# Sharing the one-hot build for the small-table lookup between the Vector and Scalar engines, with its semaphores and constants reworked

A Trainium2 kernel in raw Bass, reviewed for correctness before it was run.

## The reference

~~~python
import numpy as np
import jax
import jax.numpy as jnp
def _softmax(x, axis=-1):
    return jax.nn.softmax(x, axis=axis)
def _gelu(x):
    return jax.nn.gelu(x, approximate=True)
def _silu(x):
    return jax.nn.silu(x)
def _sigmoid(x):
    return jax.nn.sigmoid(x)
def _layernorm(x, axis=-1, eps=1e-05):
    m = jnp.mean(x, axis=axis, keepdims=True)
    v = jnp.var(x, axis=axis, keepdims=True)
    return (x - m) / jnp.sqrt(v + eps)
def _scatter_add(tgt, idx, src, axis=0):
    return tgt.at[idx].add(src)
def _segment_sum(src, seg, n):
    return jax.ops.segment_sum(src, seg, n)
kernel_name = 'mk_dlrm_tower_d1_rec_r8_5a7e67'
def setup_inputs(seed: int=0):
    np.random.seed(seed)
    _w = jnp.asarray
    def _rec_inputs():
        import jax
        import jax.numpy as jnp
        _tk = jax.random.key(seed)
        dense_ctx = jax.random.normal(jax.random.fold_in(_tk, 190), (2048, 16), jnp.float32)
        ids = jnp.stack([jax.random.randint(jax.random.fold_in(_tk, 200 + f), (2048,), 0, v, jnp.int32) for f, v in enumerate([1000, 12500, 125000, 1000, 1000, 1000, 1000, 1000, 1250, 125000, 1250, 1250, 12500, 125000, 1250, 125000, 125000, 1000, 1000, 12500, 1250, 1250, 1000, 1250, 12500, 12500, 1000, 1250, 12500, 12500, 125000, 1000])], axis=1)
        tbl_0 = 0.05 * jax.random.normal(jax.random.fold_in(_tk, 500 + 0), (1000, 16), jnp.float32)
        tbl_1 = 0.05 * jax.random.normal(jax.random.fold_in(_tk, 500 + 1), (12500, 16), jnp.float32)
        tbl_2 = 0.05 * jax.random.normal(jax.random.fold_in(_tk, 500 + 2), (125000, 16), jnp.float32)
        tbl_3 = 0.05 * jax.random.normal(jax.random.fold_in(_tk, 500 + 3), (1000, 16), jnp.float32)
        tbl_4 = 0.05 * jax.random.normal(jax.random.fold_in(_tk, 500 + 4), (1000, 16), jnp.float32)
        tbl_5 = 0.05 * jax.random.normal(jax.random.fold_in(_tk, 500 + 5), (1000, 16), jnp.float32)
        tbl_6 = 0.05 * jax.random.normal(jax.random.fold_in(_tk, 500 + 6), (1000, 16), jnp.float32)
        tbl_7 = 0.05 * jax.random.normal(jax.random.fold_in(_tk, 500 + 7), (1000, 16), jnp.float32)
        tbl_8 = 0.05 * jax.random.normal(jax.random.fold_in(_tk, 500 + 8), (1250, 16), jnp.float32)
        tbl_9 = 0.05 * jax.random.normal(jax.random.fold_in(_tk, 500 + 9), (125000, 16), jnp.float32)
        tbl_10 = 0.05 * jax.random.normal(jax.random.fold_in(_tk, 500 + 10), (1250, 16), jnp.float32)
        tbl_11 = 0.05 * jax.random.normal(jax.random.fold_in(_tk, 500 + 11), (1250, 16), jnp.float32)
        tbl_12 = 0.05 * jax.random.normal(jax.random.fold_in(_tk, 500 + 12), (12500, 16), jnp.float32)
        tbl_13 = 0.05 * jax.random.normal(jax.random.fold_in(_tk, 500 + 13), (125000, 16), jnp.float32)
        tbl_14 = 0.05 * jax.random.normal(jax.random.fold_in(_tk, 500 + 14), (1250, 16), jnp.float32)
        tbl_15 = 0.05 * jax.random.normal(jax.random.fold_in(_tk, 500 + 15), (125000, 16), jnp.float32)
        tbl_16 = 0.05 * jax.random.normal(jax.random.fold_in(_tk, 500 + 16), (125000, 16), jnp.float32)
        tbl_17 = 0.05 * jax.random.normal(jax.random.fold_in(_tk, 500 + 17), (1000, 16), jnp.float32)
        tbl_18 = 0.05 * jax.random.normal(jax.random.fold_in(_tk, 500 + 18), (1000, 16), jnp.float32)
        tbl_19 = 0.05 * jax.random.normal(jax.random.fold_in(_tk, 500 + 19), (12500, 16), jnp.float32)
        tbl_20 = 0.05 * jax.random.normal(jax.random.fold_in(_tk, 500 + 20), (1250, 16), jnp.float32)
        tbl_21 = 0.05 * jax.random.normal(jax.random.fold_in(_tk, 500 + 21), (1250, 16), jnp.float32)
        tbl_22 = 0.05 * jax.random.normal(jax.random.fold_in(_tk, 500 + 22), (1000, 16), jnp.float32)
        tbl_23 = 0.05 * jax.random.normal(jax.random.fold_in(_tk, 500 + 23), (1250, 16), jnp.float32)
        tbl_24 = 0.05 * jax.random.normal(jax.random.fold_in(_tk, 500 + 24), (12500, 16), jnp.float32)
        tbl_25 = 0.05 * jax.random.normal(jax.random.fold_in(_tk, 500 + 25), (12500, 16), jnp.float32)
        tbl_26 = 0.05 * jax.random.normal(jax.random.fold_in(_tk, 500 + 26), (1000, 16), jnp.float32)
        tbl_27 = 0.05 * jax.random.normal(jax.random.fold_in(_tk, 500 + 27), (1250, 16), jnp.float32)
        tbl_28 = 0.05 * jax.random.normal(jax.random.fold_in(_tk, 500 + 28), (12500, 16), jnp.float32)
        tbl_29 = 0.05 * jax.random.normal(jax.random.fold_in(_tk, 500 + 29), (12500, 16), jnp.float32)
        tbl_30 = 0.05 * jax.random.normal(jax.random.fold_in(_tk, 500 + 30), (125000, 16), jnp.float32)
        tbl_31 = 0.05 * jax.random.normal(jax.random.fold_in(_tk, 500 + 31), (1000, 16), jnp.float32)
        _rk = jax.random.fold_in(_tk, 7)
        W_top1 = 0.0441942 * jax.random.normal(jax.random.fold_in(_tk, 801), (512, 512), jnp.float32)
        W_top2 = 0.0441942 * jax.random.normal(jax.random.fold_in(_tk, 802), (512, 256), jnp.float32)
        W_top3 = 0.0625 * jax.random.normal(jax.random.fold_in(_tk, 803), (256, 1), jnp.float32)
        b_top1 = jnp.zeros((512,), jnp.float32)
        b_top2 = jnp.zeros((256,), jnp.float32)
        return (dense_ctx, ids, tbl_0, tbl_1, tbl_2, tbl_3, tbl_4, tbl_5, tbl_6, tbl_7, tbl_8, tbl_9, tbl_10, tbl_11, tbl_12, tbl_13, tbl_14, tbl_15, tbl_16, tbl_17, tbl_18, tbl_19, tbl_20, tbl_21, tbl_22, tbl_23, tbl_24, tbl_25, tbl_26, tbl_27, tbl_28, tbl_29, tbl_30, tbl_31, W_top1, b_top1, W_top2, b_top2, W_top3)
    dense_ctx, ids, tbl_0, tbl_1, tbl_2, tbl_3, tbl_4, tbl_5, tbl_6, tbl_7, tbl_8, tbl_9, tbl_10, tbl_11, tbl_12, tbl_13, tbl_14, tbl_15, tbl_16, tbl_17, tbl_18, tbl_19, tbl_20, tbl_21, tbl_22, tbl_23, tbl_24, tbl_25, tbl_26, tbl_27, tbl_28, tbl_29, tbl_30, tbl_31, W_top1, b_top1, W_top2, b_top2, W_top3 = _rec_inputs()
    def _L0_rec_setup():
        import jax, jax.numpy as jnp
        import numpy as np
        def _pair_indices(num_fields: int):
            row, col = ([], [])
            for i in range(num_fields - 1):
                for j in range(i + 1, num_fields):
                    row.append(i)
                    col.append(j)
            return (np.asarray(row, dtype=np.int32), np.asarray(col, dtype=np.int32))
        key = jax.random.key(seed)
        B, F, D = (2048, 32, 16)
        x = jax.random.normal(key, (B, F, D), dtype=jnp.float32)
        return {'x': x}
    _L0_rec_all = _L0_rec_setup()
    _L0_rec_in = {k: v for k, v in _L0_rec_all.items() if k in ()}
    del _L0_rec_all
    return {'dense_ctx': dense_ctx, 'ids': ids, 'tbl_0': tbl_0, 'tbl_1': tbl_1, 'tbl_2': tbl_2, 'tbl_3': tbl_3, 'tbl_4': tbl_4, 'tbl_5': tbl_5, 'tbl_6': tbl_6, 'tbl_7': tbl_7, 'tbl_8': tbl_8, 'tbl_9': tbl_9, 'tbl_10': tbl_10, 'tbl_11': tbl_11, 'tbl_12': tbl_12, 'tbl_13': tbl_13, 'tbl_14': tbl_14, 'tbl_15': tbl_15, 'tbl_16': tbl_16, 'tbl_17': tbl_17, 'tbl_18': tbl_18, 'tbl_19': tbl_19, 'tbl_20': tbl_20, 'tbl_21': tbl_21, 'tbl_22': tbl_22, 'tbl_23': tbl_23, 'tbl_24': tbl_24, 'tbl_25': tbl_25, 'tbl_26': tbl_26, 'tbl_27': tbl_27, 'tbl_28': tbl_28, 'tbl_29': tbl_29, 'tbl_30': tbl_30, 'tbl_31': tbl_31, 'W_top1': W_top1, 'b_top1': b_top1, 'W_top2': W_top2, 'b_top2': b_top2, 'W_top3': W_top3}
def reference(dense_ctx, ids, tbl_0, tbl_1, tbl_2, tbl_3, tbl_4, tbl_5, tbl_6, tbl_7, tbl_8, tbl_9, tbl_10, tbl_11, tbl_12, tbl_13, tbl_14, tbl_15, tbl_16, tbl_17, tbl_18, tbl_19, tbl_20, tbl_21, tbl_22, tbl_23, tbl_24, tbl_25, tbl_26, tbl_27, tbl_28, tbl_29, tbl_30, tbl_31, W_top1, b_top1, W_top2, b_top2, W_top3):
    import jax
    import jax.numpy as jnp
    def _L0_rec_ref(x):
        import jax, jax.numpy as jnp
        import numpy as np
        def _pair_indices(num_fields: int):
            row, col = ([], [])
            for i in range(num_fields - 1):
                for j in range(i + 1, num_fields):
                    row.append(i)
                    col.append(j)
            return (np.asarray(row, dtype=np.int32), np.asarray(col, dtype=np.int32))
        num_fields = x.shape[1]
        row, col = _pair_indices(num_fields)
        return jnp.sum(x[:, row, :] * x[:, col, :], axis=2)
    e = jnp.stack([tbl_0[ids[:, 0]], tbl_1[ids[:, 1]], tbl_2[ids[:, 2]], tbl_3[ids[:, 3]], tbl_4[ids[:, 4]], tbl_5[ids[:, 5]], tbl_6[ids[:, 6]], tbl_7[ids[:, 7]], tbl_8[ids[:, 8]], tbl_9[ids[:, 9]], tbl_10[ids[:, 10]], tbl_11[ids[:, 11]], tbl_12[ids[:, 12]], tbl_13[ids[:, 13]], tbl_14[ids[:, 14]], tbl_15[ids[:, 15]], tbl_16[ids[:, 16]], tbl_17[ids[:, 17]], tbl_18[ids[:, 18]], tbl_19[ids[:, 19]], tbl_20[ids[:, 20]], tbl_21[ids[:, 21]], tbl_22[ids[:, 22]], tbl_23[ids[:, 23]], tbl_24[ids[:, 24]], tbl_25[ids[:, 25]], tbl_26[ids[:, 26]], tbl_27[ids[:, 27]], tbl_28[ids[:, 28]], tbl_29[ids[:, 29]], tbl_30[ids[:, 30]], tbl_31[ids[:, 31]]], axis=1)
    z = _L0_rec_ref(e)
    z = z.reshape(z.shape[0], -1)
    h = jnp.concatenate([z, dense_ctx], axis=1)
    h = jnp.maximum(h @ W_top1 + b_top1, 0.0)
    h = jnp.maximum(h @ W_top2 + b_top2, 0.0)
    y = h @ W_top3
    return y
_drawn_inputs = setup_inputs
def setup_inputs(seed=0):
    import zlib
    import numpy as np
    out = dict(_drawn_inputs(seed))
    spreads = {'b_top1': (0.0, 0.1), 'b_top2': (0.0, 0.1)}
    factors = {'tbl_0': 4.938,
     'tbl_1': 4.823,
     'tbl_2': 4.627,
     'tbl_3': 4.486,
     'tbl_4': 3.969,
     'tbl_5': 5.084,
     'tbl_6': 4.379,
     'tbl_7': 4.032,
     'tbl_8': 4.652,
     'tbl_9': 4.4,
     'tbl_10': 4.424,
     'tbl_11': 4.3,
     'tbl_12': 4.211,
     'tbl_13': 4.053,
     'tbl_14': 4.747,
     'tbl_15': 4.431,
     'tbl_16': 4.121,
     'tbl_17': 4.773,
     'tbl_18': 4.191,
     'tbl_19': 4.4,
     'tbl_20': 4.221,
     'tbl_21': 4.446,
     'tbl_22': 4.568,
     'tbl_23': 4.702,
     'tbl_24': 4.664,
     'tbl_25': 4.218,
     'tbl_26': 4.504,
     'tbl_27': 4.493,
     'tbl_28': 4.703,
     'tbl_29': 4.443,
     'tbl_30': 4.5,
     'tbl_31': 4.818}
    for name, (base, spread) in spreads.items():
        noise = np.random.default_rng([zlib.crc32(name.encode()), seed]).standard_normal(out[name].shape)
        drawn = base * np.exp(spread * noise) if base else spread * noise
        out[name] = jnp.asarray(drawn.astype(out[name].dtype))
    for name, factor in factors.items():
        out[name] = (out[name] * factor).astype(out[name].dtype)
    return out
~~~

## The kernel before

This version passed the check below.

~~~python
P = 128
SPAN = 256
MOST_ROWS = 1280
MOST_SMALL = 19
def field_order(sizes):
    small = sorted((f for f, v in enumerate(sizes) if v <= MOST_ROWS), key=lambda f: (-(-sizes[f] // SPAN), f))
    small = small[:MOST_SMALL]
    return small, [f for f in range(len(sizes)) if f not in small]
def shifted_pairs(fields):
    return [(i, (i + k) % fields) for k in range(1, fields // 2 + 1)
            for i in range(fields if 2 * k < fields else fields // 2)]
def build(nc, dense, ids_flat, ids_small, ids_large, large, tbl, widths, w1, b1, w2, b2, w3, consts, out):
    import concourse.bass as bass
    from concourse import mybir
    from contextlib import ExitStack
    fp32, fp32r, bf16, i32 = mybir.dt.float32, mybir.dt.float32r, mybir.dt.bfloat16, mybir.dt.int32
    ALU, ACT = mybir.AluOpType, mybir.ActivationFunctionType
    B, L = ids_large.shape
    S = len(widths)
    F = S + L
    D = large[0].shape[1]
    DENSE = dense.shape[1]
    H1, H2 = w2.shape
    TILES = B // P
    GT = 4
    GROUPS = TILES // GT
    GB = GT * P
    HB = 2 * P
    HALVES = B // HB
    AHEAD = GT - 1
    KEEP_AHEAD = AHEAD - 1
    NPAIR = F * (F - 1) // 2
    KT1, KT2, KT3 = (NPAIR + DENSE) // P, H1 // P, H2 // P
    WRAP = F // 2
    ROW = F * D
    SHIFTS = P // F
    CAND = sum(widths)
    HIGHS = max(widths) // D
    FEW = min(widths) // D
    N_FEW = sum(w == FEW * D for w in widths)
    COLS_FEW = N_FEW * FEW * D
    OFF = [sum(widths[:f]) for f in range(S)]
    ctx = ExitStack()
    with ctx:
        def sb(name, shape, dt=fp32):
            return ctx.enter_context(nc.sbuf_tensor(name, shape, dt))
        def pb(name, shape):
            return ctx.enter_context(nc.psum_tensor(name, shape, fp32))
        def sem(name):
            return ctx.enter_context(nc.semaphore(name))
        w1_sb = sb("w1_sb", [P, 2, KT1 * H1], fp32r)
        w2_sb = sb("w2_sb", [P, 2, KT2 * H2], fp32r)
        feat = sb("feat", [P, 2, 2, KT1, GB], fp32r)
        h1 = sb("h1", [P, 2, KT2, GB], fp32r)
        h1_whole = [sb(f"h1_whole{s}", [P, GB]) for s in range(2)]
        w3_sb = sb("w3_sb", [P, KT3])
        b1_sb = sb("b1_sb", [P, KT2])
        b2_sb = sb("b2_sb", [P, KT3])
        consts_sb = sb("consts_sb", [P, consts.shape[1]])
        ident = consts_sb[:, 0:P]
        low_no = consts_sb[:, P:P + 2]
        high_no = consts_sb[:, P + 2:P + 2 + HIGHS]
        idx = [sb(f"idx{s}", [P, L], i32) for s in range(GT)]
        emb = [sb(f"emb{s}", [P, (F + WRAP) * D]) for s in range(GT)]
        prod = sb("prod", [P, KT1, P * D])
        h2 = sb("h2", [P, KT3, GB])
        y = sb("y", [1, GB])
        dense_all = sb("dense_all", [P, TILES, DENSE])
        low_b = sb("low_b", [P, S * B // P], bf16)
        ids_s = sb("ids_s", [P, TILES, S], i32)
        mask = sb("mask", [P, TILES * S, HIGHS])
        masked = sb("masked", [P, CAND])
        low_all = sb("low_all", [P, S * HB], bf16)
        onehot = [sb(f"onehot{s}", [P, 2, S * HB], bf16) for s in range(2)]
        parts = sb("parts", [P, 3, 2 * CAND], bf16)
        prod_flat = prod[:, :, :].rearrange("p k c -> p (k c)")
        tbl_sb = prod_flat[:, 0:2 * CAND]
        W1_AT = 2 * P * D
        W2_AT = W1_AT + KT1 * H1
        IDS_AT = W2_AT + KT2 * H2
        w1_whole = prod_flat[:, W1_AT:W2_AT]
        w2_whole = prod_flat[:, W2_AT:IDS_AT]
        ids_f = prod_flat[:, IDS_AT:IDS_AT + S * B // P].bitcast(i32)
        low_dram = nc.dram_tensor("low_dram", (S * B,), bf16).ap()
        cand = pb("cand", [P, 3 * 512])
        pairsT = [pb(f"pairsT{s}", [P, KT1, P]) for s in range(2)]
        dense_ps = [pb(f"dense_ps{s}", [P, GB]) for s in range(2)]
        y_ps = pb("y_ps", [P, GB])
        prep_in = sem("prep_in")
        tbl_in = sem("tbl_in")
        weights_in = sem("weights_in")
        small_in = sem("small_in")
        dense_in = sem("dense_in")
        idx_in = [sem(f"idx_in{s}") for s in range(GT)]
        gathered = [sem(f"gathered{s}") for s in range(GT)]
        low_int = sem("low_int")
        low_ready = sem("low_ready")
        low_stored = sem("low_stored")
        low_in = sem("low_in")
        high_ready = sem("high_ready")
        part_ready = [sem(f"part_ready{k}") for k in range(2)]
        rest_ready = [sem(f"rest_ready{k}") for k in range(2)]
        onehot_ready = sem("onehot_ready")
        cand_ready = sem("cand_ready")
        mask_ready = sem("mask_ready")
        cand_used = sem("cand_used")
        kept = sem("kept")
        wrapped = sem("wrapped")
        multiplied = sem("multiplied")
        prod_used = sem("prod_used")
        tiles_started = sem("tiles_started")
        weight_part = sem("weight_part")
        dense_placed = sem("dense_placed")
        feat_first = sem("feat_first")
        feat_out = sem("feat_out")
        h1_first = sem("h1_first")
        h1_whole_out = sem("h1_whole_out")
        h1_out = sem("h1_out")
        dense_done = sem("dense_done")
        dense_out = sem("dense_out")
        y_done = sem("y_done")
        y_out = sem("y_out")
        stored = sem("stored")
        ND = KT2 + KT3
        block = ctx.enter_context(nc.Block())
        @block.sync
        def _(sp):
            idx_t = ids_large.rearrange("(t p) f -> t p f", p=P)
            sp.dma_start(ids_f, ids_flat).then_inc(prep_in, 16)
            for t in range(1, GT):
                sp.dma_start(idx[t][:, :], idx_t[t, :, :]).then_inc(idx_in[t], 16)
            sp.wait_ge(low_ready, 1)
            sp.dma_start(low_dram.rearrange("(p c) -> p c", p=P), low_b[:, :]).then_inc(low_stored, 16)
            sp.wait_ge(low_stored, 16)
            def load_low(h):
                row = low_dram[h * S * HB:(h + 1) * S * HB]
                sp.dma_start(low_all[:, :], row.partition_broadcast(P)).then_inc(low_in, 16)
            load_low(0)
            sp.dma_start(consts_sb[:, :], consts).then_inc(prep_in, 16)
            sp.dma_start(ids_s[:, :, :], ids_small.rearrange("(t p) f -> p t f", p=P)).then_inc(prep_in, 16)
            sp.dma_start(dense_all[:, :, :], dense.rearrange("(t p) f -> p t f", p=P)).then_inc(dense_in, 16)
            sp.dma_start(w1_whole.rearrange("p (k n) -> p k n", k=KT1),
                         w1.rearrange("(k p) n -> p k n", p=P)).then_inc(weights_in, 16)
            sp.dma_start(w2_whole.rearrange("p (k n) -> p k n", k=KT2),
                         w2.rearrange("(k p) n -> p k n", p=P)).then_inc(weights_in, 16)
            sp.dma_start(w3_sb[:, :], w3).then_inc(small_in, 16)
            sp.dma_start(b1_sb[:, :], b1).then_inc(small_in, 16)
            sp.dma_start(b2_sb[:, :], b2).then_inc(small_in, 16)
            for h in range(1, HALVES):
                sp.wait_ge(onehot_ready, 2 * h)
                load_low(h)
                for t in (2 * h, 2 * h + 1):
                    if t >= GT:
                        sp.wait_ge(gathered[t % GT], t // GT * 16 * L)
                        sp.dma_start(idx[t % GT][:, :], idx_t[t, :, :]).then_inc(idx_in[t % GT], 16)
            out_g = out.rearrange("(g b) o -> g o b", g=GROUPS)
            for g in range(GROUPS):
                sp.wait_ge(y_out, g + 1)
                sp.dma_start(out_g[g, :, :], y[:, :]).then_inc(stored, 16)
            sp.wait_ge(stored, GROUPS * 16 + 16)
        @block.gpsimd
        def _(pool):
            def gather(g, q):
                pool.wait_ge(multiplied, g * (GT * KT1) + KT1 * (q + 1))
                pool.wait_ge(idx_in[q], g * 16 + 16)
                pool.sem_inc(tiles_started, 1)
                for f in range(L):
                    nc.gpsimd.indirect_dma_start(
                        out=emb[q][:, (S + f) * D:(S + f + 1) * D], out_offset=None, in_=large[f],
                        in_offset=bass.IndirectOffsetOnAxis(ap=idx[q][:, f:f + 1], axis=0),
                    ).then_inc(gathered[q], 16)
            gather(0, 0)
            pool.wait_ge(weight_part, 2)
            for w, whole in ((w1_sb, w1_whole), (w2_sb, w2_whole)):
                nc.gpsimd.tensor_tensor(w[:, 1, :], whole, w[:, 0, :].bitcast(fp32), ALU.subtract).then_inc(weight_part, 1)
            for q in range(1, GT):
                gather(0, q)
            with pool.Fori(1, GROUPS) as g:
                for q in range(GT):
                    gather(g, q)
        def window(t, first, step, count, size):
            a = t[:, :]
            return bass.AP(a.tensor, a.offset + first, [list(a.ap[0]), [step, count], [1, size]])
        @block.vector
        def _(dve):
            dve.sem_inc(multiplied, GT * KT1)
            dve.wait_ge(prep_in, 16)
            nc.vector.tensor_single_scalar(ids_f, ids_f, SPAN - 1, ALU.bitwise_and).then_inc(low_int, 1)
            dve.wait_ge(low_int, 1)
            nc.vector.tensor_copy(low_b[:, :], ids_f).then_inc(low_ready, 1)
            def make_onehot(half, s):
                dve.wait_ge(low_in, half * 16 + 16)
                for k in range(2):
                    nc.vector.tensor_single_scalar(onehot[s][:, k, :], low_all[:, :], low_no[:, k:k + 1],
                                                   ALU.is_equal).then_inc(onehot_ready, 1)
            def keep(t, q):
                e = emb[q]
                kinds = [(0, N_FEW, 0, FEW), (N_FEW, S - N_FEW, COLS_FEW, HIGHS)]
                tile_mask = mask[:, :, :].rearrange("p (t f) h -> p t f h", f=S)[:, t, :, :]
                dve.wait_ge(cand_used, t + 2)
                for f0, n, c0, m in kinds:
                    last = nc.vector.tensor_tensor(
                        masked[:, c0:c0 + n * m * D].rearrange("p (f h d) -> p f h d", h=m, d=D),
                        masked[:, c0:c0 + n * m * D].rearrange("p (f h d) -> p f h d", h=m, d=D),
                        tile_mask[:, f0:f0 + n, 0:m].unsqueeze(3).to_broadcast([P, n, m, D]), ALU.mult)
                last.then_inc(mask_ready, 1)
                dve.wait_ge(mask_ready, t + 2)
                for f0, n, c0, m in kinds:
                    last = nc.vector.tensor_reduce(
                        e[:, f0 * D:(f0 + n) * D].rearrange("p (f d) -> p f d", d=D),
                        masked[:, c0:c0 + n * m * D].rearrange("p (f h d) -> p f d h", h=m, d=D),
                        mybir.AxisListType.X, ALU.add)
                last.then_inc(kept, 1)
            def multiply(t, q, k):
                e = emb[q]
                dve.wait_ge(prod_used, t * KT1 + (k + 1))
                first = (k * SHIFTS + 1) * D
                whole = SHIFTS if k < KT1 - 1 else SHIFTS - 1
                last = nc.vector.tensor_tensor(
                    prod[:, k, 0:whole * ROW].rearrange("p (k r) -> p k r", r=ROW),
                    window(e, 0, 0, whole, ROW), window(e, first, D, whole, ROW), ALU.mult)
                if whole < SHIFTS:
                    last = nc.vector.tensor_tensor(prod[:, k, whole * ROW:whole * ROW + ROW // 2],
                                                   e[:, 0:ROW // 2], e[:, ROW // 2:ROW], ALU.mult)
                last.then_inc(multiplied, 1)
            def second_feat(t, g, q):
                dve.wait_ge(feat_first, t + 1)
                at = slice(q * P, (q + 1) * P)
                nc.vector.tensor_tensor(feat[:, 1, :, :, at][:, g % 2, :, :], pairsT[q % 2][:, :, :],
                                        feat[:, 0, :, :, at][:, g % 2, :, :].bitcast(fp32), ALU.subtract).then_inc(feat_out, 1)
            def second_h1(G, n):
                dve.wait_ge(h1_first, G * KT2 + (n + 1))
                nc.vector.tensor_tensor(h1[:, 1, n, :], h1_whole[n % 2][:, :], h1[:, 0, n, :].bitcast(fp32),
                                        ALU.subtract).then_inc(h1_out, 1)
            for k in range(2):
                half = slice(k * CAND, (k + 1) * CAND)
                dve.wait_ge(part_ready[k], 1)
                nc.vector.tensor_tensor(tbl_sb[:, half], tbl_sb[:, half], parts[:, 0, half], ALU.subtract).then_inc(rest_ready[k], 1)
            for k in range(2):
                half = slice(k * CAND, (k + 1) * CAND)
                dve.wait_ge(rest_ready[k], 1)
                dve.wait_ge(part_ready[k], 2)
                nc.vector.tensor_tensor(parts[:, 2, half], tbl_sb[:, half], parts[:, 1, half], ALU.subtract).then_inc(part_ready[k], 1)
            dve.wait_ge(prep_in, 3 * 16)
            make_onehot(0, 0)
            nc.vector.tensor_single_scalar(ids_s[:, :, :], ids_s[:, :, :], SPAN.bit_length() - 1,
                                           ALU.logical_shift_right).then_inc(high_ready, 1)
            dve.wait_ge(high_ready, 1)
            nc.vector.tensor_tensor(
                mask[:, :, :], ids_s[:, :, :].rearrange("p t f -> p (t f)").unsqueeze(2).to_broadcast([P, TILES * S, HIGHS]),
                high_no.unsqueeze(1).to_broadcast([P, TILES * S, HIGHS]), ALU.is_equal).then_inc(mask_ready, 1)
            make_onehot(1, 1)
            dve.wait_ge(mask_ready, 1)
            keep(0, 0)
            def group(g, first, last):
                for q in range(GT):
                    t = g * GT + q
                    dve.wait_ge(wrapped, t + 1)
                    dve.wait_ge(gathered[q], g * (16 * L) + 16 * L)
                    multiply(t, q, 0)
                    multiply(t, q, 1)
                    if q % 2 == 0 and not last:
                        dve.wait_ge(cand_ready, t + 2)
                        make_onehot(g * 2 + (q // 2 + 2), q // 2)
                    if first and q == 0:
                        dve.wait_ge(weight_part, 4)
                    if not first and q == 2:
                        second_h1(g - 1, 0)
                        second_h1(g - 1, 1)
                    multiply(t, q, 2)
                    multiply(t, q, 3)
                    if first and q == 0:
                        nc.vector.memset(prod[:, KT1 - 1, (P - DENSE) * D:P * D], 0.0).then_inc(dense_placed, 1)
                        keep(1, 1)
                    if q:
                        second_feat(t - 1, g, q - 1)
                    elif not first:
                        second_feat(t - 1, g - 1, GT - 1)
                    if not first and q == 2:
                        second_h1(g - 1, 2)
                        second_h1(g - 1, 3)
                    if not (last and q >= 2):
                        keep(t + KEEP_AHEAD, (q + KEEP_AHEAD) % GT)
            group(0, True, False)
            with dve.Fori(1, GROUPS - 1) as g:
                group(g, False, False)
            group(GROUPS - 1, False, True)
            second_feat(TILES - 1, GROUPS - 1, GT - 1)
            for n in range(KT2):
                second_h1(GROUPS - 1, n)
        @block.tensor
        def _(pe):
            pe.sem_inc(prod_used, KT1)
            def look_up(t, q):
                pe.wait_ge(onehot_ready, t + 2 - q % 2)
                pe.wait_ge(cand_used, t + 1)
                s, c = q // 2, (q % 2) * P
                for f in range(S):
                    for k in range(2):
                        for part in range(3):
                            last = nc.tensor.matmul(
                                cand[:, OFF[f]:OFF[f] + widths[f]],
                                onehot[s][:, k, f * HB + c:f * HB + c + P],
                                parts[:, part, k * CAND + OFF[f]:k * CAND + OFF[f] + widths[f]],
                                start=(k == 0 and part == 0), stop=(k == 1 and part == 2))
                last.then_inc(cand_ready, 1)
            def transpose_and_sum(t, q):
                pe.wait_ge(feat_out, t + 1)
                for k in range(KT1):
                    if k == KT1 - 1:
                        pe.wait_ge(dense_placed, t + 2)
                    pe.wait_ge(multiplied, t * KT1 + (GT * KT1 + k + 1))
                    src = prod[:, k, :].rearrange("p (q d) -> p d q", d=D)
                    for d in range(D):
                        last = nc.tensor.matmul(pairsT[q % 2][:, k, :], src[:, d, :], ident, is_transpose=True,
                                                start=(d == 0), stop=(d == D - 1))
                    last.then_inc(prod_used, 1)
            def product(ps, w, x, n, m, kt):
                for k in range(kt):
                    for i, j in ((0, 0), (0, 1), (1, 0)):
                        last = nc.tensor.matmul(ps[:, :], w[:, i, k * n + m * P:k * n + (m + 1) * P], x(j, k),
                                                start=(k + i + j == 0), stop=(k == kt - 1 and i == 1))
                last.then_inc(dense_done, 1)
            def layer_12(G, n):
                pe.wait_ge(dense_out, G * ND + (n + 1))
                if n < KT2:
                    if n == 0:
                        pe.wait_ge(feat_out, G * GT + (GT + 2))
                    product(dense_ps[n % 2], w1_sb, lambda j, k: feat[:, j, :, k, :][:, G % 2, :], H1, n, KT1)
                else:
                    if n == KT2:
                        pe.wait_ge(h1_out, G * KT2 + (KT2 + 2))
                    product(dense_ps[n % 2], w2_sb, lambda j, k: h1[:, j, k, :], H2, n - KT2, KT2)
            def layer_3(G):
                pe.wait_ge(dense_out, G * ND + (ND + 2))
                for k in range(KT3):
                    last = nc.tensor.matmul(y_ps[0:1, :], w3_sb[:, k:k + 1], h2[:, k, :],
                                            start=(k == 0), stop=(k == KT3 - 1))
                last.then_inc(y_done, 1)
            def dense_piece(G, q):
                if q < GT - 1:
                    layer_12(G, 2 * q)
                    layer_12(G, 2 * q + 1)
                else:
                    layer_3(G)
            for k in range(2):
                pe.wait_ge(part_ready[k], 3)
            for t in range(AHEAD):
                look_up(t, t)
            pe.wait_ge(small_in, 3 * 16)
            pe.wait_ge(prep_in, 3 * 16)
            def group(g, first, last):
                for q in range(GT):
                    t = g * GT + q
                    if first and q == 0:
                        transpose_and_sum(t, q)
                        look_up(AHEAD, AHEAD)
                        pe.wait_ge(weight_part, 4)
                        continue
                    if not (last and q):
                        look_up(t + AHEAD, (q + AHEAD) % GT)
                    transpose_and_sum(t, q)
                    if not first:
                        dense_piece(g - 1, q)
            group(0, True, False)
            with pe.Fori(1, GROUPS - 1) as g:
                group(g, False, False)
            group(GROUPS - 1, False, True)
            for q in range(GT):
                dense_piece(GROUPS - 1, q)
        @block.scalar
        def _(act):
            act.sem_inc(feat_out, 2)
            act.sem_inc(cand_used, 1)
            act.sem_inc(dense_out, 2)
            act.sem_inc(h1_out, 2)
            act.sem_inc(stored, 16)
            act.dma_start(idx[0][:, :], ids_large[0:P, :]).then_inc(idx_in[0], 16)
            act.dma_start(tbl_sb, tbl).then_inc(tbl_in, 16)
            act.wait_ge(tbl_in, 16)
            for k in range(2):
                half = slice(k * CAND, (k + 1) * CAND)
                nc.scalar.copy(parts[:, 0, half], tbl_sb[:, half]).then_inc(part_ready[k], 1)
            for k in range(2):
                half = slice(k * CAND, (k + 1) * CAND)
                act.wait_ge(rest_ready[k], 1)
                nc.scalar.copy(parts[:, 1, half], tbl_sb[:, half]).then_inc(part_ready[k], 1)
            act.wait_ge(weights_in, 2 * 16)
            for w, whole in ((w1_sb, w1_whole), (w2_sb, w2_whole)):
                nc.scalar.copy(w[:, 0, :], whole).then_inc(weight_part, 1)
            def store_cand(t):
                if not (isinstance(t, int) and t == 0):
                    act.wait_ge(kept, t)
                act.wait_ge(cand_ready, t + 1)
                nc.scalar.copy(masked[:, :], cand[:, 0:CAND]).then_inc(cand_used, 1)
            def wrap(t, q):
                act.wait_ge(kept, t + 1)
                nc.scalar.copy(emb[q][:, ROW:ROW + WRAP * D], emb[q][:, 0:WRAP * D]).then_inc(wrapped, 1)
            def place_dense(t):
                act.wait_ge(prod_used, t * KT1 + KT1)
                nc.scalar.copy(prod[:, KT1 - 1, (P - DENSE) * D:P * D].rearrange("p (f d) -> p f d", d=D)[:, :, 0],
                               dense_all[:, t, :]).then_inc(dense_placed, 1)
            def first_feat(t, g, q):
                act.wait_ge(prod_used, t * KT1 + 2 * KT1)
                nc.scalar.copy(feat[:, 0, :, :, q * P:(q + 1) * P][:, g % 2, :, :], pairsT[q % 2][:, :, :]
                               ).then_inc(feat_first, 1)
            def dense_piece(G, q):
                if q < GT - 1:
                    for n in (2 * q, 2 * q + 1):
                        act.wait_ge(dense_done, G * ND + (n + 1))
                        if n < KT2:
                            act.wait_ge(h1_out, G * KT2 + (n + 1))
                            nc.scalar.activation(h1_whole[n % 2][:, :], dense_ps[n % 2][:, :], ACT.Relu,
                                                 bias=b1_sb[:, n:n + 1]).then_inc(dense_out, 1)
                            act.wait_ge(dense_out, G * ND + (n + 3))
                            nc.scalar.copy(h1[:, 0, n, :], h1_whole[n % 2][:, :]).then_inc(h1_first, 1)
                        else:
                            m = n - KT2
                            nc.scalar.activation(h2[:, m, :], dense_ps[n % 2][:, :], ACT.Relu,
                                                 bias=b2_sb[:, m:m + 1]).then_inc(dense_out, 1)
                else:
                    act.wait_ge(y_done, G + 1)
                    act.wait_ge(stored, G * 16 + 16)
                    nc.scalar.copy(y[:, :], y_ps[0:1, :]).then_inc(y_out, 1)
            store_cand(0)
            wrap(0, 0)
            store_cand(1)
            act.wait_ge(dense_in, 16)
            def group(g, first, last):
                for q in range(GT):
                    t = g * GT + q
                    if first and q == 0:
                        act.wait_ge(dense_placed, 1)
                    place_dense(t)
                    if first and q == 0:
                        wrap(1, 1)
                        store_cand(2)
                    if not (last and q >= 2):
                        wrap(t + KEEP_AHEAD, (q + KEEP_AHEAD) % GT)
                    if not (last and q):
                        store_cand(t + AHEAD)
                    first_feat(t, g, q)
                    if not first:
                        dense_piece(g - 1, q)
            act.wait_ge(small_in, 3 * 16)
            group(0, True, False)
            with act.Fori(1, GROUPS - 1) as g:
                group(g, False, False)
            group(GROUPS - 1, False, True)
            for q in range(GT):
                dense_piece(GROUPS - 1, q)
def kernel(**inputs):
    import numpy as np
    import concourse.bacc as bacc
    from concourse import mybir
    from concourse.bass_utils import run_bass_kernel_spmd as run
    ids = np.asarray(inputs["ids"])
    B, F = ids.shape
    tables = [np.asarray(inputs[f"tbl_{f}"]) for f in range(F)]
    D = tables[0].shape[1]
    small, large = field_order([t.shape[0] for t in tables])
    order = small + large
    row_of = {}
    for i in range(F - 1):
        for j in range(i + 1, F):
            row_of[i, j] = len(row_of)
    w1 = np.asarray(inputs["W_top1"])
    rows = [row_of[min(order[i], order[j]), max(order[i], order[j])] for i, j in shifted_pairs(F)]
    rows += range(len(rows), w1.shape[0])
    highs = [-(-tables[f].shape[0] // SPAN) for f in small]
    blocks = []
    for f, n in zip(small, highs):
        padded = np.zeros((n * SPAN, D), np.float32)
        padded[:tables[f].shape[0]] = tables[f]
        blocks.append(padded.reshape(n, 2, P, D).transpose(2, 1, 0, 3).reshape(P, 2, n * D))
    tbl = np.concatenate(blocks, axis=2)
    HB = 2 * P
    ids_flat = np.ascontiguousarray(ids[:, small].reshape(B // HB, HB, len(small)).transpose(0, 2, 1)).reshape(P, -1)
    consts = np.zeros((P, P + 2 + max(highs)), np.float32)
    consts[:, :P] = np.eye(P, dtype=np.float32)
    consts[:, P] = np.arange(P)
    consts[:, P + 1] = np.arange(P, 2 * P)
    consts[:, P + 2:] = np.arange(max(highs))
    b1, b2, w3 = (np.asarray(inputs[k]) for k in ("b_top1", "b_top2", "W_top3"))
    host = {
        "dense": np.asarray(inputs["dense_ctx"]),
        "ids_flat": ids_flat,
        "ids_small": np.ascontiguousarray(ids[:, small]),
        "ids_large": np.ascontiguousarray(ids[:, large]),
        "tbl": tbl.reshape(P, -1),
        "w1": np.ascontiguousarray(w1[rows]),
        "b1": np.ascontiguousarray(b1.reshape(-1, P).T),
        "w2": np.asarray(inputs["W_top2"]),
        "b2": np.ascontiguousarray(b2.reshape(-1, P).T),
        "w3": np.ascontiguousarray(w3.reshape(-1, P).T),
        "consts": consts,
    }
    names = list(host)
    for f in large:
        host[f"tbl_{f}"] = tables[f]
    nc = bacc.Bacc("TRN2", target_bir_lowering=False, num_devices=1)
    ap = {k: nc.dram_tensor(f"in_{k}", v.shape, mybir.dt.from_np(v.dtype), kind="ExternalInput").ap()
          for k, v in host.items()}
    out = nc.dram_tensor("out_y", (B, 1), mybir.dt.float32, kind="ExternalOutput").ap()
    build(nc, ap["dense"], ap["ids_flat"], ap["ids_small"], ap["ids_large"], [ap[f"tbl_{f}"] for f in large],
          ap["tbl"], [n * D for n in highs], ap["w1"], ap["b1"], ap["w2"], ap["b2"], ap["w3"], ap["consts"], out)
    r = run(nc, [{f"in_{k}": v for k, v in host.items()}], core_ids=[0])
    return r.results[0]["out_y"]
~~~

## The change

The lookup of the small tables multiplies a one-hot matrix by the table blocks, and the Vector engine used to build both 128-row halves of that matrix for every 256 samples. The change keeps row half 0 on the Vector engine and, from the third batch of samples on, moves row half 1 to the Scalar engine as `Relu(1 - Abs(low - row))`, which is exactly 1 on a match and 0 otherwise. The Scalar work is cut into four instructions placed around `first_feat`. `onehot_ready` becomes one semaphore per row half, and `distance_ready` tells the sync engine when the ids buffer may be refilled.

~~~diff
--- before.py
+++ after.py
@@ -58,9 +58,11 @@
         b2_sb = sb("b2_sb", [P, KT3])
         consts_sb = sb("consts_sb", [P, consts.shape[1]])
         ident = consts_sb[:, 0:P]
         low_no = consts_sb[:, P:P + 2]
-        high_no = consts_sb[:, P + 2:P + 2 + HIGHS]
+        minus_low_no = consts_sb[:, P + 2:P + 3]
+        one = consts_sb[:, P + 3:P + 4]
+        high_no = consts_sb[:, P + 4:P + 4 + HIGHS]
         idx = [sb(f"idx{s}", [P, L], i32) for s in range(GT)]
         emb = [sb(f"emb{s}", [P, (F + WRAP) * D]) for s in range(GT)]
         prod = sb("prod", [P, KT1, P * D])
         h2 = sb("h2", [P, KT3, GB])
@@ -99,9 +101,10 @@
         low_in = sem("low_in")
         high_ready = sem("high_ready")
         part_ready = [sem(f"part_ready{k}") for k in range(2)]
         rest_ready = [sem(f"rest_ready{k}") for k in range(2)]
-        onehot_ready = sem("onehot_ready")
+        onehot_ready = [sem(f"onehot_ready{k}") for k in range(2)]
+        distance_ready = sem("distance_ready")
         cand_ready = sem("cand_ready")
         mask_ready = sem("mask_ready")
         cand_used = sem("cand_used")
         kept = sem("kept")
@@ -121,8 +124,9 @@
         y_done = sem("y_done")
         y_out = sem("y_out")
         stored = sem("stored")
         ND = KT2 + KT3
+        FIELDS_HALF = ((0, S // 2 * HB), (S // 2 * HB, S * HB))
         block = ctx.enter_context(nc.Block())
         @block.sync
         def _(sp):
             idx_t = ids_large.rearrange("(t p) f -> t p f", p=P)
@@ -146,9 +150,13 @@
             sp.dma_start(w3_sb[:, :], w3).then_inc(small_in, 16)
             sp.dma_start(b1_sb[:, :], b1).then_inc(small_in, 16)
             sp.dma_start(b2_sb[:, :], b2).then_inc(small_in, 16)
             for h in range(1, HALVES):
-                sp.wait_ge(onehot_ready, 2 * h)
+                sp.wait_ge(onehot_ready[0], 2 * h)
+                if h <= 2:
+                    sp.wait_ge(onehot_ready[1], 2 * h)
+                else:
+                    sp.wait_ge(distance_ready, 2 * (h - 2))
                 load_low(h)
                 for t in (2 * h, 2 * h + 1):
                     if t >= GT:
                         sp.wait_ge(gathered[t % GT], t // GT * 16 * L)
@@ -187,13 +195,13 @@
             dve.wait_ge(prep_in, 16)
             nc.vector.tensor_single_scalar(ids_f, ids_f, SPAN - 1, ALU.bitwise_and).then_inc(low_int, 1)
             dve.wait_ge(low_int, 1)
             nc.vector.tensor_copy(low_b[:, :], ids_f).then_inc(low_ready, 1)
-            def make_onehot(half, s):
+            def make_onehot(half, s, ks):
                 dve.wait_ge(low_in, half * 16 + 16)
-                for k in range(2):
+                for k in ks:
                     nc.vector.tensor_single_scalar(onehot[s][:, k, :], low_all[:, :], low_no[:, k:k + 1],
-                                                   ALU.is_equal).then_inc(onehot_ready, 1)
+                                                   ALU.is_equal).then_inc(onehot_ready[k], 2)
             def keep(t, q):
                 e = emb[q]
                 kinds = [(0, N_FEW, 0, FEW), (N_FEW, S - N_FEW, COLS_FEW, HIGHS)]
                 tile_mask = mask[:, :, :].rearrange("p (t f) h -> p t f h", f=S)[:, t, :, :]
@@ -241,16 +249,16 @@
                 dve.wait_ge(rest_ready[k], 1)
                 dve.wait_ge(part_ready[k], 2)
                 nc.vector.tensor_tensor(parts[:, 2, half], tbl_sb[:, half], parts[:, 1, half], ALU.subtract).then_inc(part_ready[k], 1)
             dve.wait_ge(prep_in, 3 * 16)
-            make_onehot(0, 0)
+            make_onehot(0, 0, (0, 1))
             nc.vector.tensor_single_scalar(ids_s[:, :, :], ids_s[:, :, :], SPAN.bit_length() - 1,
                                            ALU.logical_shift_right).then_inc(high_ready, 1)
             dve.wait_ge(high_ready, 1)
             nc.vector.tensor_tensor(
                 mask[:, :, :], ids_s[:, :, :].rearrange("p t f -> p (t f)").unsqueeze(2).to_broadcast([P, TILES * S, HIGHS]),
                 high_no.unsqueeze(1).to_broadcast([P, TILES * S, HIGHS]), ALU.is_equal).then_inc(mask_ready, 1)
-            make_onehot(1, 1)
+            make_onehot(1, 1, (0, 1))
             dve.wait_ge(mask_ready, 1)
             keep(0, 0)
             def group(g, first, last):
                 for q in range(GT):
@@ -260,9 +268,9 @@
                     multiply(t, q, 0)
                     multiply(t, q, 1)
                     if q % 2 == 0 and not last:
                         dve.wait_ge(cand_ready, t + 2)
-                        make_onehot(g * 2 + (q // 2 + 2), q // 2)
+                        make_onehot(g * 2 + (q // 2 + 2), q // 2, (0,))
                     if first and q == 0:
                         dve.wait_ge(weight_part, 4)
                     if not first and q == 2:
                         second_h1(g - 1, 0)
@@ -291,9 +299,10 @@
         @block.tensor
         def _(pe):
             pe.sem_inc(prod_used, KT1)
             def look_up(t, q):
-                pe.wait_ge(onehot_ready, t + 2 - q % 2)
+                for k in range(2):
+                    pe.wait_ge(onehot_ready[k], t + 2 - q % 2)
                 pe.wait_ge(cand_used, t + 1)
                 s, c = q // 2, (q % 2) * P
                 for f in range(S):
                     for k in range(2):
@@ -392,8 +401,19 @@
                 if not (isinstance(t, int) and t == 0):
                     act.wait_ge(kept, t)
                 act.wait_ge(cand_ready, t + 1)
                 nc.scalar.copy(masked[:, :], cand[:, 0:CAND]).then_inc(cand_used, 1)
+            def distance(half, s, part):
+                cols = slice(*FIELDS_HALF[part])
+                act.wait_ge(low_in, half * 16 + 16)
+                nc.scalar.activation(onehot[s][:, 1, cols], low_all[:, cols], ACT.Abs,
+                                     bias=minus_low_no).then_inc(distance_ready, 1)
+            def near(half, s, part):
+                cols = slice(*FIELDS_HALF[part])
+                act.wait_ge(distance_ready, half * 2 - 2)
+                last = nc.scalar.activation(onehot[s][:, 1, cols], onehot[s][:, 1, cols], ACT.Relu, bias=one, scale=-1.0)
+                if part:
+                    last.then_inc(onehot_ready[1], 2)
             def wrap(t, q):
                 act.wait_ge(kept, t + 1)
                 nc.scalar.copy(emb[q][:, ROW:ROW + WRAP * D], emb[q][:, 0:WRAP * D]).then_inc(wrapped, 1)
             def place_dense(t):
@@ -438,9 +458,17 @@
                     if not (last and q >= 2):
                         wrap(t + KEEP_AHEAD, (q + KEEP_AHEAD) % GT)
                     if not (last and q):
                         store_cand(t + AHEAD)
+                    half = g * 2 + (q // 2 + 2)
+                    split = q % 2 == 0 and not last
+                    if split:
+                        distance(half, q // 2, 0)
+                        distance(half, q // 2, 1)
+                        near(half, q // 2, 0)
                     first_feat(t, g, q)
+                    if split:
+                        near(half, q // 2, 1)
                     if not first:
                         dense_piece(g - 1, q)
             act.wait_ge(small_in, 3 * 16)
             group(0, True, False)
@@ -475,13 +503,15 @@
         blocks.append(padded.reshape(n, 2, P, D).transpose(2, 1, 0, 3).reshape(P, 2, n * D))
     tbl = np.concatenate(blocks, axis=2)
     HB = 2 * P
     ids_flat = np.ascontiguousarray(ids[:, small].reshape(B // HB, HB, len(small)).transpose(0, 2, 1)).reshape(P, -1)
-    consts = np.zeros((P, P + 2 + max(highs)), np.float32)
+    consts = np.zeros((P, P + 4 + max(highs)), np.float32)
     consts[:, :P] = np.eye(P, dtype=np.float32)
     consts[:, P] = np.arange(P)
     consts[:, P + 1] = np.arange(P, 2 * P)
-    consts[:, P + 2:] = np.arange(max(highs))
+    consts[:, P + 2] = -consts[:, P + 1]
+    consts[:, P + 3] = 1
+    consts[:, P + 4:] = np.arange(max(highs))
     b1, b2, w3 = (np.asarray(inputs[k]) for k in ("b_top1", "b_top2", "W_top3"))
     host = {
         "dense": np.asarray(inputs["dense_ctx"]),
         "ids_flat": ids_flat,
~~~

## The check

The check is the build for the chip, then a run in the instruction-level simulator with its race detector on. The run must end, and the outputs must be finite and agree with the reference within bounds. The ways it can end:

A. it passes
B. a data race: two accesses to the same memory (SBUF, PSUM or DRAM) that nothing orders, a PSUM bank conflict among them
C. a semaphore race: a wait that different increments can meet, or an increment or clear that is not ordered with a wait and can change what the wait sees
D. deadlock or hang: instructions wait on each other for ever, whether the build finds the cycle, the simulator stops, or the run times out
E. NaN or inf turns up in an output or on the way
F. wrong values: finite, but they differ from the reference by more than the check allows
G. a read of memory that was never written or still holds another tile's data, or an access out of bounds
H. the build refuses the kernel: no space, an operand or instruction that the hardware rules do not allow, or a check of the builder such as low-precision accumulation
I. the chip stops the program with an error

## The review, before the run

Sizes: S=19, HB=256, 8 halves, 16 tiles, 4 groups. The Vector engine builds halves 0 and 1 completely. Groups 0 to 2 build halves 2 to 7, and the last group builds none.

**`low_all` refill (highest risk).** Both engines now read it.
- `load_low(h)` must follow the Vector read of half h-1. `sp.wait_ge(onehot_ready[0], 2 * h)` covers that at 2 per half.
- It must also follow the row-half-1 read. For h of 1 and 2 the reader is Vector, covered by `onehot_ready[1] >= 2 * h`.
- For h >= 3 the reader is `distance`, with two increments per half from half 2. Through half h-1 that is 2(h-2), the value awaited.
- Both readers wait for `low_in >= half * 16 + 16`, so no earlier load can satisfy their wait.

**`onehot[s][:, 1]` reuse.** At even t, `distance` overwrites the slot used by tiles t and t+1. `store_cand(t + AHEAD)` runs just before it and waits for `cand_ready >= t + 4`, so those lookups are finished. `split` requires `not last`, so that store is always present. Vector keeps its own `cand_ready, t + 2` wait for row half 0.

**Inside the Scalar engine.** `near` reads what `distance` wrote and waits for `half * 2 - 2`: 2 at half 2, 4 at half 3, 14 at half 7. These equal the totals after both parts. Only part 1 of `near` signals. That relies on in-order completion, as the unsignalled first instruction of `keep` already does on Vector.

**`onehot_ready[1]` with two producers.** Vector adds 4 and Scalar adds 6×2, giving 16. The largest wait is 15+2-1=16 for tile 15, and 14+2=16 for tile 14. Scalar's first increment follows `low_in` of half 2. That load is issued only after SP saw `onehot_ready[1] >= 4`, so the two producers are ordered. Scalar's increment for half h also follows the lookups that waited for the earlier value.

**Deadlock.** PE needs half t/2+2 for `look_up(t+4)`, issued at step t+1.
- Scalar finishes that half at step t, after `first_feat(t)`, which needs only `transpose_and_sum(t)`.
- `store_cand(3)` at step 0 needs `look_up(3)`, which PE issues right after transposing tile 0.
- SP's load of half t/2+2 needs the distance from step t-2 and gathers of tiles t-2 and t-1; neither depends on step t of Scalar.
- `dense_piece` comes after both `near` calls of its step, so it cannot withhold that step's one-hot.

**Constants.** The array is P+4+5 wide. Column P+2 is -(128+p), column P+3 is 1, and `high_no` moves to P+4 on host and device alike. Scalar has no direct `prep_in` wait. It reaches its first use through `kept` and `cand_ready`, whose producers waited for `prep_in >= 48`. The Pool read of `w1_whole` already relies on such an indirect chain.

**Numerics.** Ids 0..255 and distances up to 255 are exact in bf16. 1-0=1, and every distance of 1 or more clips to 0. The Trainium skill's "ScalarE: Activation LUTs" lists relu and abs among the cheap functions present in every table set, so the exact formula needs no special set.

**Coverage and space.** `FIELDS_HALF` is (0, 2304) and (2304, 4864), all of S*HB. SBUF is about 208,900 bytes per partition and grows by only 8 before padding, inside roughly 212,992 usable. PSUM use is unchanged.

**Least trusted place.** `.then_inc(onehot_ready[k], 2)` on a compute instruction, and the same on the activation. Earlier compute instructions all add 1, and only `sem_inc` and DMAs add more. The overview page of the Trainium skill says compute semaphores step by 1, so a strict builder could object. The existing `act.sem_inc(feat_out, 2)` shows that an engine queue can add an immediate above 1, so refusal seems unlikely. The other small doubt is whether the simulator accepts `ACT.Abs`.

Chances: A 82%, B 4%, C 3%, D 3%, E 0.5%, F 1.5%, G 0.5%, H 5%, I 0.5%.

Forecast: A.

## The result

The version passed the check.

## Why

The check passed, with the race detector on. The orderings below come from the code. The slips named are not run.

**Refilling `low_all`.** From half 2 on, Vector and Scalar both read this buffer, and SP overwrites it.
- Vector's read is covered by `sp.wait_ge(onehot_ready[0], 2 * h)`.
- Scalar's read is covered by `sp.wait_ge(distance_ready, 2 * (h - 2))`. At h=3 it asks for 2, the two parts of half 2. At h=7 it asks for 10, the five halves 2 to 6.
- Without the second wait, the load could overwrite ids that Scalar is still reading.
- With `h - 1` in place of `h - 2`, SP would stand before `load_low(3)` waiting for 4. Scalar would have given 2. Vector would stand in step 2 at `dve.wait_ge(low_in, half * 16 + 16)`, waiting for that same load, and Scalar's step 2 would stand at `wrap`, waiting for the `keep` that Vector had not reached, so none of the three could move.

**Two producers of `onehot_ready[1]`.** Vector adds 2 for each of halves 0 and 1. Scalar adds 2 for each of halves 2 to 7, and only under `if part:`.
- The total is 16, and the largest wait, for tiles 14 and 15, is also 16.
- The increments cannot come in the wrong order. SP issues the load of half 2 only after this semaphore shows 4, and Scalar's first `distance` waits for that load.
- An increment of 1 would give 5 after half 2, while `look_up` of tile 4 waits for 6: a hang.
- An increment of 2 from both parts would count a half as finished too early, and the matmuls could read columns still holding distances.

**Reuse of the one-hot slots.** At an even tile t, the slot being rewritten last served tiles t and t+1, so `cand_ready` must have reached t+2.
- Vector waits for exactly that before it rewrites row half 0.
- Scalar rewrites row half 1 after `store_cand(t + AHEAD)`, which waits for t+4.
- `split` is off in the whole last group, and the store is absent only in that group's later steps, so the build never runs without the store.

**In-place second pass.** `near` reads what `distance` wrote on the same engine. The wait `half * 2 - 2` is 2 at half 2 and 14-2=12 at half 7, exactly the count after both parts of that half. The `Abs` result is therefore complete before `Relu` replaces it.

**New path from Scalar to Vector.** At even t from 2 to 10, Vector's step t now waits for a load that needs Scalar's `distance` of step t-2.
- That `distance` stands after `wrap` for tile t, which needs Vector's `keep` at the end of step t-2.
- All of these come before Vector's step t, so no cycle forms.

**Values.** Low ids and row numbers lie in 0 to 255, and so do the distances. Each is an integer that bf16 holds exactly. `scale=-1.0` with bias `one` turns distance 0 into 1 and any larger distance into 0.
- The bias is `-consts[:, P + 1]`, the second row half. Negating column P would have matched rows 0 to 127 again and given wrong sums.
- Host and device both move `high_no` to column P+4. Moving it on the host only would have spoiled the mask.

**Constants.** Scalar has no `prep_in` wait. Its `kept` waits cover it: Vector does `keep` after `dve.wait_ge(prep_in, 3 * 16)`.

The version before, which passed the same check, carries the unchanged parts. The evidence does not show whether the change saves time, or how each ordering would fail if it were left out. One pass on the checked inputs says nothing about an id span above 256, where bf16 would no longer hold every integer.

## On a chip

Some compute instructions now add 2 to a semaphore, while the Trainium skill's "Trainium Kernel Development and Optimization" says compute semaphores step by 1. The build and simulator accepted the 2, but no run on a chip is shown. It is also left open whether the last `near` instruction's increment covers the unsignalled one before it on silicon; nothing shown measures that for two Scalar writes.

## The review in hindsight

The forecast was right. What decided it was counting both sides with real numbers: 4 from Vector plus 12 from Scalar against a largest wait of 16, and 2(h-2) of `distance_ready` against the halves already read.

Its least trusted place, `.then_inc(onehot_ready[k], 2)`, proved acceptable to the build. The argument from `act.sem_inc(feat_out, 2)` was an analogy rather than a proof, and the review treated it so by leaving 5% on a refusal.

One number in the review was wrong: the wait of `near` at half 7 is 12, not 14, and `distance_ready` reaches only 12 in all, so a wait of 14 would have hung. One gap is also real though harmless. The deadlock section followed PE, Scalar and SP, but did not walk Vector's side. Vector now waits in step t for a load held behind Scalar's `distance` of step t-2, and that Scalar step itself waits for Vector's `keep` through `wrap`. The line "neither depends on step t of Scalar" does not close that loop. Placing `keep` at the end of Vector's step t-2 does.

## What to carry to other kernels

When part of one engine's work moves to a second engine, list every buffer the moved part reads as well as those it writes; each refill must then be ordered behind both readers. If a semaphore's producer changes partway through, total the increments against the largest wait and find the line that keeps the new producer behind the old one. Then follow the new waits through every engine, including the one that gave the work away, in code order. A formula that replaces a comparison should be checked for exactness over the whole range of its inputs in the stored dtype.
